# A change to a kernel

A Trainium2 kernel in Tile for eight cores. Each change is traced through the code before it is run; then its result is given, and at the end why.

## The inputs

From the reference program:

~~~python
kernel_name = 'mk_xattn_ffn_d1_seqx_r4_475a6a'
~~~

The reference program's inputs, by name, type and shape, before any split over the cores:

~~~text
x: bfloat16 [2, 512, 512]
ctx_2048: bfloat16 [2, 1024, 512]
L0_xattn_q_w: bfloat16 [512, 512]
L0_xattn_q_b: bfloat16 [512]
L0_xattn_k_w: bfloat16 [512, 512]
L0_xattn_k_b: bfloat16 [512]
L0_xattn_v_w: bfloat16 [512, 512]
L0_xattn_v_b: bfloat16 [512]
L0_xattn_k_img_w: bfloat16 [512, 512]
L0_xattn_k_img_b: bfloat16 [512]
L0_xattn_v_img_w: bfloat16 [512, 512]
L0_xattn_v_img_b: bfloat16 [512]
L0_xattn_o_w: bfloat16 [512, 512]
L0_xattn_o_b: bfloat16 [512]
L0_xattn_norm_q_w: bfloat16 [512]
L0_xattn_norm_k_w: bfloat16 [512]
L0_xattn_norm_k_img_w: bfloat16 [512]
L0_ffn_in_gamma: bfloat16 [512]
L0_ffn_in_beta: bfloat16 [512]
L0_ffn_agg_w: bfloat16 [512, 512]
L0_ffn_agg_b: bfloat16 [512]
L0_ffn_pn_gamma: bfloat16 [512]
L0_ffn_pn_beta: bfloat16 [512]
L0_ffn_d1_w: bfloat16 [512, 2048]
L0_ffn_d1_b: bfloat16 [2048]
L0_ffn_d2_w: bfloat16 [2048, 512]
L0_ffn_d2_b: bfloat16 [512]
L0_ffn_bc_w: bfloat16 [512, 512]
L0_ffn_bc_b: bfloat16 [512]
L0_ffn_gate_w: bfloat16 [512, 512]
L0_ffn_gate_b: bfloat16 [512]
L0_ffn_out_gamma: bfloat16 [512]
L0_ffn_out_beta: bfloat16 [512]
~~~

## The kernel

This version passes the check below.

~~~python
import math
import concourse.bass as bass
from concourse import mybir
from concourse.masks import make_identity
BF = mybir.dt.bfloat16
F32 = mybir.dt.float32
AF = mybir.ActivationFunctionType
ALU = mybir.AluOpType
AX = mybir.AxisListType
A8 = ("core_a", "core_b", "hbm")
A4 = ("core_b", "hbm")
def input_shard_spec():
    s = {"ctx_2048": ("core_a", None, None)}
    for n in ("q", "k", "v", "k_img", "v_img"):
        s[f"L0_xattn_{n}_w"] = (A4, None)
        s[f"L0_xattn_{n}_b"] = (A4,)
    for n in ("q", "k", "k_img"):
        s[f"L0_xattn_norm_{n}_w"] = (A4,)
    s["L0_ffn_d1_w"] = (None, A8)
    s["L0_ffn_d1_b"] = (A8,)
    s["L0_ffn_d2_w"] = (A8, None)
    return s
ERF_P = [-2.72614225801306e-10, 2.77068142495902e-08, -2.10102402082508e-06, -5.69250639462346e-05,
         -7.34990630326855e-04, -2.95459980854025e-03, -1.60960333262415e-02]
ERF_Q = [0.0, 0.0, -1.45660718464996e-05, -2.13374055278905e-04, -1.68282697438203e-03, -7.37332916720468e-03,
         -1.42647390514189e-02]
def kernel(tc, ins, outs):
    nc = tc.nc
    V, S, G, T = nc.vector, nc.scalar, nc.gpsimd, nc.tensor
    out = outs[0]
    X = lambda n: ins["L0_xattn_" + n]
    Fn = lambda n: ins["L0_ffn_" + n]
    with tc.sbuf_pool(name="sb", bufs=1) as sb, tc.psum_pool(name="psc", bufs=2) as psc, \
            tc.psum_pool(name="poz", bufs=1) as poz, tc.psum_pool(name="pm", bufs=2) as pm, tc.manual_schedule():
        _n = [0]
        def tl(shape, dt=F32, name=None):
            _n[0] += 1
            return sb.tile(shape, dt, name=(name or "t") + str(_n[0]))
        r_ss = tl([128, 8, 12], F32, "r_ss")
        r_al = tl([128, 8, 1], BF, "r_al")
        rst9 = [tl([128, 9, 8], F32, "rst9") for _ in range(4)]
        r_at = tl([128, 8, 64], BF, "r_at")
        r_fin = tl([128, 8, 512], BF, "r_fin")
        shared = [r_ss, r_al, r_at, r_fin]
        pm_i = [0]
        def bank(dt=F32):
            return pm.tile([128, 512 if dt == F32 else 1024], dt, name="m")
        with tc.collective(replica_groups=[list(range(8))], shared_outs=[t[:] for t in shared] + [t[:, 0:8, :] for t in rst9], sems=8) as cc:
            sems = list(cc.sems)
            ctx = tl([128, 8, 512], BF, "ctx")
            csrc = ins["ctx_2048"][0].rearrange("(t p) c -> p t c", p=128)
            wn = {}
            for n in ("k_img", "k", "q", "v_img", "v"):
                wn[n] = tl([128, 512], BF, "w" + n)
            vec = tl([45, 128], BF, "vec")
            row = lambda ap: ap.rearrange("(r f) -> r f", f=128)
            chunked = lambda ap: ap.rearrange("(t p) c -> p t c", p=128)
            one = lambda ap: ap.rearrange("(o f) -> o f", o=1)
            D = nc.sync.dma_start
            ident = tl([128, 128], BF, "ident")
            make_identity(nc, ident[:])
            vecK = tl([5, 128], BF, "vecK")
            vecA = tl([2, 128], BF, "vecA")
            xs = tl([128, 4, 512], BF, "xs")
            qb = tl([128, 128], BF, "qb")
            V.memset(qb[:], 0.0)
            bS = nc.sync.partition_id()
            xsrc = ins["x"][bass.ds(bS // 4, 1)].rearrange("o (t p) c -> p (o t) c", p=128)
            S.dma_start(out=wn["k_img"][:], in_=X("k_img_w")[:, :])
            S.dma_start(out=ctx[:, 0:2], in_=csrc[:, 0:2])
            D(out=xs[:, 0:2], in_=xsrc[:, 0:2])
            S.dma_start(out=wn["k"][:], in_=X("k_w")[:, :])
            D(out=xs[:, 2:4], in_=xsrc[:, 2:4])
            S.dma_start(out=ctx[:, 2:4], in_=csrc[:, 2:4])
            S.preload_act_table_set("natural_log_exp_and_others")
            G.dma_start(out=vecA[0:1, :], in_=row(X("k_b")[:]))
            G.dma_start(out=vecA[1:2, :], in_=row(X("k_img_b")[:]))
            D(out=ctx[:, 4:6], in_=csrc[:, 4:6])
            D(out=ctx[:, 6:8], in_=csrc[:, 6:8])
            D(out=wn["q"][:], in_=X("q_w")[:, :])
            D(out=wn["v_img"][:], in_=X("v_img_w")[:, :])
            D(out=wn["v"][:], in_=X("v_w")[:, :])
            G.dma_start(out=qb[0:1, :], in_=one(X("q_b")[:]))
            for r, ap in enumerate((X("norm_q_w"), X("norm_k_w"), X("norm_k_img_w"), X("v_b"), X("v_img_b"))):
                G.dma_start(out=vecK[r:r + 1, :], in_=row(ap[:]))
            own = tl([128, 4, 512], BF, "own")
            D(out=own[:], in_=chunked(X("o_w")[:, :]))
            for r, ap in ((0, Fn("d1_b")), (2, Fn("in_gamma")), (6, Fn("in_beta")), (10, Fn("agg_b")), (14, Fn("pn_gamma")),
                          (18, Fn("pn_beta")), (22, Fn("d2_b")), (26, X("o_b"))):
                k = ap.shape[0] // 128
                D(out=vec[r:r + k, :], in_=row(ap[:]))
            for b in range(2):
                D(out=vec[30 + 4 * b:34 + 4 * b, :], in_=ins["x"][b, 511, :].rearrange("(c f) -> c f", f=128))
            aggw = tl([128, 4, 512], BF, "aggw")
            D(out=aggw[:], in_=chunked(Fn("agg_w")[:, :]))
            d1 = tl([128, 4, 256], BF, "d1")
            D(out=d1[:], in_=chunked(Fn("d1_w")[:, :]))
            d2 = tl([128, 2, 512], BF, "d2")
            D(out=d2[:], in_=chunked(Fn("d2_w")[:, :]))
            rows = tl([1, 3, 512], BF, "rows")
            for i, ap in enumerate((X("o_b"), Fn("bc_b"), Fn("gate_b"))):
                D(out=rows[:, i], in_=one(ap[:]))
            bcw = tl([128, 4, 512], BF, "bcw")
            D(out=bcw[:], in_=chunked(Fn("bc_w")[:, :]))
            gw = tl([128, 4, 512], BF, "gw")
            D(out=gw[:], in_=chunked(Fn("gate_w")[:, :]))
            xres = tl([128, 512], BF, "xres")
            for b in range(2):
                D(out=xres[64 * b:64 * b + 64, :], in_=ins["x"][b, bass.ds(bS * 64, 64), :])
            og = tl([128, 512], BF, "og")
            D(out=og[:], in_=one(Fn("out_gamma")[:]).broadcast_to([128, 512]))
            ob = tl([128, 512], BF, "ob")
            D(out=ob[:], in_=one(Fn("out_beta")[:]).broadcast_to([128, 512]))
            ones = tl([128, 512], BF, "ones")
            V.memset(ones[:], 1.0)
            bV = V.partition_id()
            sq2 = tl([128, 128], F32, "sq2")
            V.memset(sq2[:], math.sqrt(2.0) / 512.0)
            onesm = tl([128, 128], BF, "onesm")
            V.memset(onesm[:], 1.0)
            V.memset(onesm[0:1, :], 0.0)
            ind = tl([128, 4], F32, "ind")
            V.memset(ind[:], 0.0)
            for h in range(4):
                V.memset(ind[32 * h:32 * h + 32, h:h + 1], 1.0)
            eps = tl([128, 2], F32, "eps")
            V.memset(eps[:, 0:1], 1e-6)
            V.memset(eps[:, 1:2], 1e-5)
            mhalf = tl([128, 2], F32, "mhalf")
            V.memset(mhalf[:], -0.5)
            onef = tl([1, 128], F32, "onef")
            V.memset(onef[:], 1.0)
            ep4 = tl([1, 16], F32, "ep4")
            V.memset(ep4[:], 0.0)
            V.memset(ep4[0:1, 2:4], 2e-6)
            sD0 = tl([128, 4, 2, 7], F32, "sD0")
            V.memset(sD0[:], 0.0)
            sC = tl([128, 4, 2, 7], F32, "sC")
            for i, v in enumerate(ERF_P):
                V.memset(sC[:, :, 0, i:i + 1], v)
            for i, v in enumerate(ERF_Q):
                V.memset(sC[:, :, 1, i:i + 1], v)
            sel = tl([2, 128], BF, "sel")
            G.memset(sel[:], 1.0)
            G.affine_select(out=sel[:], in_=sel[:], pattern=[[1, 128]], compare_op=ALU.is_ge, fill=0.0, base=0, channel_multiplier=-64)
            G.affine_select(out=sel[:], in_=sel[:], pattern=[[-1, 128]], compare_op=ALU.is_ge, fill=0.0, base=63, channel_multiplier=64)
            wps = bank()
            for _ in range(6):
                T.matmul(wps[:], ones[:, 0:128], ones[:], start=True, stop=True)
            tb = [0]
            def tbank():
                tb[0] += 1
                k = tb[0] % 4
                if k == 1:
                    return poz.tile([128, 1024], BF, name="O")
                if k == 3:
                    return poz.tile([128, 1024], BF, name="Z")
                return bank(BF)
            cpy = {"v": V.tensor_copy, "s": S.copy}
            wT = {}
            def wtrans(n, e):
                ps = tbank()
                for c in range(4):
                    T.transpose(ps[:, 128 * c:128 * c + 128], wn[n][:, 128 * c:128 * c + 128], ident[:])
                wT[n] = tl([128, 4, 128], BF, "wT" + n)
                cpy[e](wT[n][:].rearrange("p a b -> p (a b)"), ps[:, 0:512])
            ctxT = tl([128, 4, 1024], BF, "ctxT")
            def ctrans(p):
                for half in range(2):
                    ps = tbank()
                    for ci in range(2):
                        for t in range(2):
                            c = 2 * half + ci
                            T.transpose(ps[:, 256 * ci + 128 * t:256 * ci + 128 * t + 128], ctx[:, 2 * p + t, 128 * c:128 * c + 128], ident[:])
                    cpy["vs"[half]](ctxT[:, 2 * half:2 * half + 2, 256 * p:256 * p + 256], ps[:, 0:512].rearrange("p (a b) -> p a b", a=2))
            kT = tl([128, 1024], BF, "kT")
            kq = tl([128, 1024], BF, "kq")
            xn = tl([128, 4, 512], BF, "xn")
            bst = tl([128, 4, 6], F32, "bst")
            mv = tl([128, 4, 2], F32, "mv")
            lnt = tl([128, 4], F32, "lnt")
            rx = tl([128, 4], F32, "rx")
            xT = tl([128, 4, 512], BF, "xT")
            def xstats(t0):
                for t in (t0, t0 + 1):
                    V.bn_stats(bst[:, t], xs[:, t])
                for t in (t0, t0 + 1):
                    V.bn_aggr(mv[:, t], bst[:, t])
            def xnorm(t0):
                S.activation(lnt[:, t0:t0 + 2], mv[:, t0:t0 + 2, 1], AF.Ln, bias=eps[:, 1:2])
                S.activation(rx[:, t0:t0 + 2], lnt[:, t0:t0 + 2], AF.Exp, scale=-0.5)
                for t, e in ((t0, V), (t0 + 1, V)):
                    e.tensor_scalar(xn[:, t], xs[:, t], mv[:, t, 0:1], rx[:, t:t + 1], op0=ALU.subtract, op1=ALU.mult)
            def kevac(pp, lo, hi, o, bi, sq=True):
                n = hi - lo
                V.tensor_scalar(kT[:, lo:hi], pp[:, o:o + n], colA[:, bi:bi + 1], None, op0=ALU.add)
                if sq:
                    S.activation(kq[:, lo:hi], kT[:, lo:hi], AF.Square)
            vv = tl([128, 8, 128], BF, "vv")
            vim = tl([1, 128], BF, "vim")
            psV = []
            def vproj(hf):
                psV.append(psc.tile([128, 512], F32, name="sc"))
                for t in range(4 * hf, 4 * hf + 4):
                    w = "v_img" if t < 2 else "v"
                    for c in range(4):
                        T.matmul(psV[hf][:, 128 * (t % 4):128 * (t % 4) + 128], ctxT[:, c, 128 * t:128 * t + 128], wT[w][:, c], start=c == 0, stop=c == 3)
            def xbn(t):
                V.bn_stats(bst[:, t], xs[:, t])
            def xag(t0):
                for t in (t0, t0 + 1):
                    V.bn_aggr(mv[:, t], bst[:, t])
                S.activation(lnt[:, t0:t0 + 2], mv[:, t0:t0 + 2, 1], AF.Ln, bias=eps[:, 1:2])
                S.activation(rx[:, t0:t0 + 2], lnt[:, t0:t0 + 2], AF.Exp, scale=-0.5)
            def xap(t):
                V.tensor_scalar(xn[:, t], xs[:, t], mv[:, t, 0:1], rx[:, t:t + 1], op0=ALU.subtract, op1=ALU.mult)
            wtrans("k_img", "s")
            xbn(0)
            ctrans(0)
            wtrans("k", "s")
            xbn(1)
            xag(0)
            wp = psc.tile([128, 1024], F32, name="sc")
            for _ in range(5):
                T.matmul(wp[:, 0:256], ones[:, 0:128], ones[:, 0:256], start=True, stop=True)
            psv = tbank()
            T.transpose(psv[:, 0:2], vecA[:], ident[0:2, 0:2])
            colA = tl([128, 2], F32, "colA")
            V.tensor_copy(colA[:], psv[:, 0:2])
            xbn(2)
            ctrans(1)
            xbn(3)
            xag(2)
            ctrans(2)
            psA = psc.tile([128, 1024], F32, name="sc")
            for c in range(4):
                T.matmul(psA[:, 0:257], wT["k_img"][:, c], ctxT[:, c, 0:257], start=c == 0, stop=c == 3)
            kevac(psA, 0, 257, 0, 1, False)
            for c in range(4):
                T.matmul(psA[:, 512:767], wT["k"][:, c], ctxT[:, c, 257:512], start=c == 0, stop=c == 3)
            ctrans(3)
            kevac(psA, 257, 512, 512, 0, False)
            G.tensor_tensor(kq[:, 0:512], kT[:, 0:512], kT[:, 0:512], op=ALU.mult)
            wtrans("q", "s")
            wtrans("v_img", "s")
            xap(0)
            xap(1)
            psB = psc.tile([128, 512], F32, name="sc")
            for c in range(4):
                T.matmul(psB[:], wT["k"][:, c], ctxT[:, c, 512:1024], start=c == 0, stop=c == 3)
            wtrans("v", "s")
            xap(2)
            xap(3)
            V.tensor_scalar(kT[:, 512:1024], psB[:], colA[:, 0:1], None, op0=ALU.add)
            vproj(0)
            S.activation(kq[:, 512:1024], kT[:, 512:1024], AF.Square)
            for c in range(4):
                ps = tbank()
                for t in range(4):
                    T.transpose(ps[:, 128 * t:128 * t + 128], xn[:, t, 128 * c:128 * c + 128], ident[:])
                cpy["vs"[c % 2]](xT[:, c], ps[:, 0:512])
                if c == 1:
                    S.copy(vv[:, 0:4].rearrange("p a b -> p (a b)"), psV[0][:])
            vproj(1)
            psm = bank()
            for c in range(4):
                T.matmul(psm[0:1, 0:128], ctxT[:, c, 256:257], wT["v_img"][:, c], start=c == 0, stop=c == 3)
            V.tensor_copy(vim[:], psm[0:1, 0:128])
            pss = bank()
            for t in range(8):
                T.matmul(pss[:, t:t + 1], kq[:, 128 * t:128 * t + 128], ones[:, 0:1], start=True, stop=True)
            ssl = tl([128, 12], F32, "ssl")
            V.tensor_copy(ssl[:, 0:8], pss[:, 0:8])
            V.tensor_copy(vv[:, 4:8].rearrange("p a b -> p (a b)"), psV[1][:])
            psq = psc.tile([128, 1024], F32, name="sc")
            pq_ = lambda t: psq[:, 512 * (t // 2) + 128 * (t % 2):512 * (t // 2) + 128 * (t % 2) + 128]
            junk = tl([128, 512], BF, "junk")
            for t in range(4):
                o = pq_(t)
                T.matmul(o, ones[:, 0:128], qb[:], start=True, stop=False)
                for c in range(4):
                    T.matmul(o, xT[:, c, 128 * t:128 * t + 128], wT["q"][:, c], start=False, stop=c == 3)
            for t in range(4):
                S.activation(junk[:, 128 * t:128 * t + 128], pq_(t), AF.Square, accum_out=ssl[:, 8 + t:9 + t])
            n1 = cc.remote_dma_broadcast_einops(r_ss[:], ssl[:], remote_sem=sems[0], repeat="R p f -> S p R f")
            psv = bank(BF)
            T.transpose(psv[:, 0:5], vecK[:], ident[0:5, 0:5])
            colK = tl([128, 5], F32, "colK")
            V.tensor_copy(colK[:], psv[:, 0:5])
            V.memset(vv[0:1, 2, :], 0.0)
            wqk = tl([128, 2], F32, "wqk")
            for i in range(2):
                V.scalar_tensor_tensor(out=wqk[:, i:i + 1], in0=colK[:, 0:1], scalar=1.0 / math.sqrt(32.0), in1=colK[:, 1 + i:2 + i],
                                       op0=ALU.mult, op1=ALU.mult)
            indw = tl([128, 2, 4], F32, "indw")
            for i in range(2):
                V.tensor_scalar(indw[:, i], ind[:], wqk[:, i:i + 1], None, op0=ALU.mult)
            qbd = tl([128, 4], BF, "qbd")
            qbi = tl([128, 4], BF, "qbi")
            vb = tl([128, 1], F32, "vb")
            V.tensor_tensor(vb[:], colK[:, 3:4], colK[:, 4:5], op=ALU.add)
            oT = tl([128, 4, 512], BF, "oT")
            for c in range(4):
                ps = tbank()
                for t in range(4):
                    T.transpose(ps[:, 128 * t:128 * t + 128], own[:, t, 128 * c:128 * c + 128], ident[:])
                cpy["vs"[c % 2]](oT[:, c], ps[:, 0:512])
            cc.wait_inc(sems[0], n1, acquire=[r_ss[:]])
            sst = tl([128, 12], F32, "sst")
            V.reduce_sum(sst[:], r_ss[:, bass.ds((bV // 4) * 4, 4), :].rearrange("p r t -> p t r"), axis=AX.X)
            rl = tl([128, 12], F32, "rl")
            rs = tl([128, 12], F32, "rs")
            S.activation(rl[:], sst[:], AF.Ln, scale=1.0 / 512.0, bias=eps[:, 0:1])
            S.activation(rs[:], rl[:], AF.Exp, scale=-0.5)
            qs = tl([128, 4, 128], BF, "qs")
            V.tensor_tensor(qs[:].rearrange("p (a t) d -> p a t d", a=2), psq[:].rearrange("p (a t d) -> p a t d", a=2, d=128)[:, :, 0:2, :],
                            rs[:, 8:12].rearrange("p (a t) -> p a t", a=2).unsqueeze(3).broadcast_to([128, 2, 2, 128]), op=ALU.mult)
            psT = tbank()
            for t in range(4):
                T.transpose(psT[:, 128 * t:128 * t + 128], qs[:, t], ident[:])
            qT = tl([128, 512], BF, "qT")
            V.tensor_copy(qT[:], psT[:, 0:512])
            qm = tl([128, 4, 512], BF, "qm")
            qmi = tl([128, 4, 512], BF, "qmi")
            V.tensor_scalar(qbd[:], indw[:, 0], qT[:, 511:512], None, op0=ALU.mult)
            V.tensor_scalar(qbi[:], indw[:, 1], qT[:, 511:512], None, op0=ALU.mult)
            for h in range(4):
                V.tensor_scalar(qm[:, h], qT[:], indw[:, 0, h:h + 1], None, op0=ALU.mult)
            psO = {}
            aT = {}
            P = {}
            def scores(t, hp):
                ps = psc.tile([128, 1024], F32, name="sc")
                for i in range(2):
                    T.matmul(ps[:, 512 * i:512 * i + 512], kT[:, 128 * t:128 * t + 128], (qmi if t < 2 else qm)[:, 2 * hp + i, :], start=True, stop=True)
                if t == 2:
                    for i in range(2):
                        T.matmul(ps[0:1, 512 * i:512 * i + 512], kT[:, 256:257], qmi[:, 2 * hp + i, :], start=True, stop=True)
                p = tl([128, 1024], BF, "P")
                P[t, hp] = p
                return ps, p
            def expo(t, ps, p):
                S.activation(p[:], ps[:], AF.Exp, scale=rs[:, t:t + 1])
            def av(t, a, first, last, zz):
                if first and zz == 0:
                    psO[a] = (poz.tile([128, 512], F32, name="O"), poz.tile([128, 512], F32, name="Z"))
                d = psO[a][zz]
                for h in range(4):
                    p = P[t, h // 2][:, 512 * (h % 2):512 * (h % 2) + 512]
                    hs = slice(32 * h, 32 * h + 32)
                    if t == 2 and a == 0:
                        l, rr = (ones[0:1, 0:32] if zz else vim[0:1, hs]), p[0:1, :]
                    elif zz:
                        l, rr = (onesm if t == 2 else ones)[:, 0:32], p
                    else:
                        l, rr = vv[:, t, hs], p
                    T.matmul(d[hs, :], l, rr, start=first, stop=last, tile_position=(0, 32 * h), skip_group_check=True)
            def norm(a):
                o, z = psO[a]
                lz = tl([128, 512], F32, "lz")
                S.activation(lz[:], z[:], AF.Ln)
                S.activation(lz[:], lz[:], AF.Exp, scale=-1.0)
                res = tl([128, 512], F32, "aT")
                V.tensor_tensor(res[:], o[:], lz[:], op=ALU.mult)
                aT[a] = res
            bc8 = lambda a: a.unsqueeze(1).broadcast_to([128, 4, 2])
            gcol = lambda i: cols[:, i:i + 4].unsqueeze(2).broadcast_to([128, 4, 2])
            sqt = [tl([128, 4, 2, 2], F32, "sqt") for _ in range(2)]
            cols = tl([128, 45], F32, "cols")
            cs = tl([128, 2], F32, "cs")
            b1 = tl([128, 2], F32, "b1")
            bcs = tl([2, 512], BF, "bcs")
            rsq2 = math.sqrt(0.5)
            def fin_stats(sq, e_mm=True):
                V.scalar_tensor_tensor(out=sq[:, :, 1, :], in0=sq[:, :, 0, :], scalar=math.sqrt(2.0), in1=sq[:, :, 0, :], op0=ALU.mult, op1=ALU.mult)
            def stat_mm(sq):
                ps = bank()
                T.matmul(ps[:, 0:16], onef[:], ep4[:], start=True, stop=False)
                T.matmul(ps[:, 0:16], sq2[:], sq[:].rearrange("p c k b -> p (c k b)"), start=False, stop=True)
                return ps
            def var_of(ps):
                m4 = tl([128, 4], F32, "m4")
                var = tl([128, 2], F32, "var")
                V.reduce_sum(m4[:], ps[:, 0:16].rearrange("p (c k) -> p k c", c=4), axis=AX.X)
                for b in range(2):
                    V.scalar_tensor_tensor(out=var[:, b:b + 1], in0=m4[:, b:b + 1], scalar=m4[:, b:b + 1], in1=m4[:, 2 + b:3 + b],
                                           op0=ALU.mult, op1=ALU.subtract, reverse1=True)
                return m4, var
            def chain():
                psl = bank()
                for t in range(2, 8):
                    T.matmul(psl[:, 4 * t:4 * t + 4], kT[:, 128 * t:128 * t + 128], qbd[:], start=True, stop=True)
                for t in range(2):
                    T.matmul(psl[:, 4 * t:4 * t + 4], kT[:, 128 * t:128 * t + 128], qbi[:], start=True, stop=True)
                T.matmul(psl[0:1, 8:12], kT[:, 256:257], qbi[:], start=True, stop=True)
                sl = tl([128, 8, 4], F32, "sl")
                V.tensor_tensor(sl[:], psl[:, 0:32].rearrange("p (t h) -> p t h", h=4), rs[:, 0:8].unsqueeze(2).broadcast_to([128, 8, 4]), op=ALU.mult)
                pl = tl([128, 8, 4], BF, "pl")
                S.activation(pl[:], sl[:], AF.Exp)
                for h in range(4):
                    V.tensor_scalar(qmi[:, h], qT[:], indw[:, 1, h:h + 1], None, op0=ALU.mult)
                yield 0.0
                psa = bank()
                seqs = {0: [(0, 0), (1, 0), (2, 1)], 1: [(2, 2), (3, 0), (4, 0), (5, 0), (6, 0), (7, 0)]}
                for z in (1, 0):
                    for a in range(2):
                        ts = seqs[a]
                        for i, (t, m) in enumerate(ts):
                            st, sp = i == 0, i == len(ts) - 1
                            o = psa[:, 8 * z + 4 * a:8 * z + 4 * a + 4]
                            if m == 1:
                                T.matmul(o, ones[0:1, 0:128] if z else vim[:], pl[0:1, t, :], start=st, stop=sp)
                            else:
                                T.matmul(o, (onesm[:] if m == 2 else ones[:, 0:128]) if z else vv[:, t, :], pl[:, t, :], start=st, stop=sp)
                rz = tl([128, 2, 4], F32, "rz")
                rzf = rz[:].rearrange("p a h -> p (a h)")
                V.reciprocal(rzf, psa[:, 8:16])
                V.tensor_tensor(rz[:], rz[:], ind[:].unsqueeze(1).broadcast_to([128, 2, 4]), op=ALU.mult)
                V.tensor_tensor(rzf, psa[:, 0:8], rzf, op=ALU.mult)
                al0 = tl([128, 1], F32, "al0")
                V.reduce_sum(al0[:], rzf, axis=AX.X)
                al = tl([128, 1], BF, "al")
                V.tensor_tensor(al[:], al0[:], vb[:], op=ALU.add)
                n2 = cc.remote_dma_broadcast_einops(r_al[:], al[:], remote_sem=sems[1], repeat="R p f -> S p R f")
                yield 0.2
                psv = bank(BF)
                T.transpose(psv[:, 0:38], vec[0:38, :], ident[0:38, 0:38])
                V.tensor_copy(cols[:, 0:38], psv[:, 0:38])
                base = tl([128, 4, 2], F32, "base")
                V.tensor_tensor(base[:], cols[:, 30:38].rearrange("p (b c) -> p c b", c=4), gcol(26), op=ALU.add)
                yield 1.2
                cc.wait_inc(sems[1], n2, acquire=[r_al[:]])
                ps = bank()
                for oc in range(4):
                    for j in range(4):
                        T.matmul(ps[:, 2 * oc:2 * oc + 2], oT[:, j, 128 * oc:128 * oc + 128],
                                 r_al[:].rearrange("p (b j) o -> p j (b o)", j=4)[:, j, :], start=j == 0, stop=j == 3)
                sq = sqt[0]
                V.tensor_tensor(sq[:, :, 0, :], ps[:, 0:8].rearrange("p (c b) -> p c b", b=2), base[:], op=ALU.add)
                fin_stats(sq)
                yield 0.8
                ps = stat_mm(sq)
                m4, var = var_of(ps)
                w = tl([128, 2], F32, "w")
                V.tensor_scalar(w[:], var[:], 0.5 * (1 + 1e-6), 1e-11 - 1e-6 * (1 + 1e-6), op0=ALU.mult, op1=ALU.add)
                V.tensor_scalar(w[:], w[:], 1e-11, None, op0=ALU.max)
                r = tl([128, 2], F32, "r")
                G.tensor_tensor(r[:], w[:], mhalf[:], op=ALU.pow)
                m = tl([128, 2], F32, "m")
                V.tensor_scalar(m[:], m4[:, 0:2], rsq2, None, op0=ALU.mult)
                y = tl([128, 4, 2], F32, "y")
                V.tensor_tensor(y[:], sq[:, :, 0, :], bc8(m[:]), op=ALU.subtract)
                V.tensor_tensor(y[:], y[:], gcol(2), op=ALU.mult)
                yb = tl([128, 4, 2], BF, "yb")
                V.tensor_tensor(y[:], y[:], bc8(r[:]), op=ALU.mult)
                V.tensor_tensor(yb[:], y[:], gcol(6), op=ALU.add)
                gb = tl([128, 4, 2], BF, "gb")
                V.tensor_copy(gb[:], cols[:, 14:22].rearrange("p (g c) -> p c g", c=4))
                yield 2.6
                pf = bank()
                for hc in range(2):
                    for c in range(4):
                        T.matmul(pf[:, 2 * hc:2 * hc + 2], d1[:, c, 128 * hc:128 * hc + 128], gb[:, c, :], start=c == 0, stop=c == 3)
                ps = bank()
                for oc in range(4):
                    for c in range(4):
                        T.matmul(ps[:, 2 * oc:2 * oc + 2], aggw[:, c, 128 * oc:128 * oc + 128], yb[:, c, :], start=c == 0, stop=c == 3)
                V.tensor_scalar(cs[:], pf[:, 0:4].rearrange("p (h g) -> p g h", g=2)[:, 0], rsq2, None, op0=ALU.mult)
                V.tensor_tensor(b1[:], pf[:, 0:4].rearrange("p (h g) -> p g h", g=2)[:, 1], cols[:, 0:2], op=ALU.add)
                V.tensor_scalar(b1[:], b1[:], rsq2, None, op0=ALU.mult)
                sq = sqt[1]
                V.tensor_tensor(sq[:, :, 0, :], ps[:, 0:8].rearrange("p (c b) -> p c b", b=2), gcol(10), op=ALU.add)
                for s in range(4):
                    tg = tl([128, 4, 2], BF, "tg")
                    fin_stats(sq)
                    V.tensor_tensor(tg[:], sq[:, :, 0, :], gcol(14), op=ALU.mult)
                    yield 0.9 if s == 0 else 0.5
                    ps = stat_mm(sq)
                    pd = bank()
                    for hc in range(2):
                        for c in range(4):
                            T.matmul(pd[:, 2 * hc:2 * hc + 2], d1[:, c, 128 * hc:128 * hc + 128], tg[:, c, :], start=c == 0, stop=c == 3)
                    m4, var = var_of(ps)
                    r = tl([128, 2], F32, "r")
                    G.tensor_tensor(r[:], var[:], mhalf[:], op=ALU.pow)
                    pd3 = pd[:, 0:4].rearrange("p (h b) -> p h b", b=2)
                    pre = tl([128, 2, 2], F32, "pre")
                    for b in range(2):
                        V.scalar_tensor_tensor(out=pre[:, :, b], in0=cs[:], scalar=m4[:, b:b + 1], in1=pd3[:, :, b],
                                               op0=ALU.mult, op1=ALU.subtract, reverse1=True)
                    nxt = rst9[s]
                    V.tensor_tensor(nxt[:, 8, :].rearrange("p (c b) -> p c b", b=2), sq[:, :, 0, :], gcol(22), op=ALU.add)
                    zs = tl([128, 2, 2], F32, "zs")
                    for b in range(2):
                        V.scalar_tensor_tensor(out=zs[:, :, b], in0=pre[:, :, b], scalar=r[:, b:b + 1], in1=b1[:], op0=ALU.mult, op1=ALU.add)
                    zf = zs[:].rearrange("p h b -> p (h b)")
                    zc = tl([128, 4], F32, "zc")
                    V.tensor_scalar(zc[:], zf, 4.0, -4.0, op0=ALU.min, op1=ALU.max)
                    zcb = zc[:].unsqueeze(2).unsqueeze(3).broadcast_to([128, 4, 2, 6])
                    V.tensor_tensor(sD0[:, :, :, 1:7], zcb, zcb, op=ALU.mult)
                    zh = tl([128, 4], F32, "zh")
                    V.tensor_scalar(zh[:], zf, rsq2, None, op0=ALU.mult)
                    pq = tl([128, 4, 2, 7], F32, "pq")
                    fl = lambda a: a.rearrange("p a b c -> p (a b c)")
                    V.tensor_tensor_scan(fl(pq[:]), fl(sD0[:]), fl(sC[:]), 0.0, op0=ALU.mult, op1=ALU.add)
                    rq = tl([128, 4], F32, "rq")
                    V.reciprocal(rq[:], pq[:, :, 1, 6])
                    u = tl([128, 4], F32, "u")
                    V.tensor_tensor(u[:], zc[:], pq[:, :, 0, 6], op=ALU.mult)
                    V.tensor_tensor(u[:], u[:], rq[:], op=ALU.mult)
                    gl = tl([128, 2, 2], BF, "gl")
                    V.scalar_tensor_tensor(out=gl[:].rearrange("p h b -> p (h b)"), in0=u[:], scalar=1.0, in1=zh[:], op0=ALU.add, op1=ALU.mult)
                    yield 3.4
                    ps = bank()
                    for oc in range(4):
                        for hc in range(2):
                            T.matmul(ps[:, 2 * oc:2 * oc + 2], d2[:, hc, 128 * oc:128 * oc + 128], gl[:, hc, :], start=hc == 0, stop=hc == 1)
                    o = tl([128, 8], F32, "po")
                    V.tensor_copy(o[:], ps[:, 0:8])
                    n = cc.remote_dma_broadcast_einops(nxt[:, 0:8, :], o[:], remote_sem=sems[2 + s], repeat="R p f -> S p R f")
                    yield 1.6
                    cc.wait_inc(sems[2 + s], n, acquire=[nxt[:]])
                    sq = sqt[s % 2]
                    V.reduce_sum(sq[:, :, 0, :], nxt[:].rearrange("p r (c b) -> p c b r", b=2), axis=AX.X)
                thb = tl([128, 4, 2], BF, "thb")
                V.tensor_copy(thb[:], sq[:, :, 0, :])
                yield 0.4
                ps = bank()
                T.matmul(ps[0:2, :], ones[0:1, 0:2], rows[:, 1], start=True, stop=False)
                for c in range(4):
                    T.matmul(ps[0:2, :], thb[:, c, :], bcw[:, c], start=False, stop=c == 3)
                V.tensor_copy(bcs[:], ps[0:2, :])
            def rowstats(src, e):
                st = tl([128, 6], F32, "st")
                V.bn_stats(st[:], src)
                m = tl([128, 2], F32, "m")
                V.bn_aggr(m[:], st[:])
                r = tl([128, 1], F32, "r")
                V.tensor_scalar(r[:], m[:, 1:2], e, None, op0=ALU.add)
                r2 = tl([128, 1], F32, "r")
                G.tensor_tensor(r2[:], r[:], mhalf[:, 0:1], op=ALU.pow)
                return m, r2
            ep = {}
            def bulk():
                units = [(t, hp) for t in (3, 4, 5, 6, 7, 2, 0, 1) for hp in range(2)]
                pend = []
                for (t, hp) in units:
                    ps, p = scores(t, hp)
                    expo(t, ps, p)
                    if pend:
                        pend.pop(0)()
                    if hp == 1:
                        if t == 2:
                            def f1(z):
                                av(2, 1, False, True, z)
                            def f2():
                                f1(1)
                                norm(1)
                            pend += [lambda: f1(0), f2]
                            pend += [lambda: (av(2, 0, True, False, 0), av(2, 0, True, False, 1))]
                        elif t < 2:
                            pend += [lambda t=t: av(t, 0, False, t == 1, 0), lambda t=t: av(t, 0, False, t == 1, 1)]
                        else:
                            pend += [lambda t=t: av(t, 1, t == 3, False, 0), lambda t=t: av(t, 1, t == 3, False, 1)]
                    yield 1.05
                for f in pend:
                    f()
                norm(0)
                S.preload_act_table_set("sigmoid_and_others")
                V.tensor_tensor(aT[0][:], aT[0][:], aT[1][:], op=ALU.add)
                at = tl([128, 512], BF, "at")
                V.tensor_scalar(at[:], aT[0][:], vb[:], None, op0=ALU.add)
                n7 = cc.remote_dma_broadcast_einops(r_at[:], at[:].rearrange("p (s f) -> p s f", s=8), remote_sem=sems[6], rearrange="R p S f -> S p R f")
                x1 = psc.tile([128, 512], F32, name="sc")
                ep["x1"] = x1
                for b in range(2):
                    T.matmul(x1[64 * b:64 * b + 64, :], ident[:, 64 * b:64 * b + 64], xres[:], start=True, stop=False,
                             tile_position=(0, 64 * b), skip_group_check=True)
                for b in range(2):
                    T.matmul(x1[64 * b:64 * b + 64, :], ones[0:1, 0:64], rows[:, 0], start=False, stop=False,
                             tile_position=(0, 64 * b), skip_group_check=True)
                yield 3.5
                cc.wait_inc(sems[6], n7, acquire=[r_at[:]])
                for j in range(4):
                    for b in range(2):
                        T.matmul(x1[64 * b:64 * b + 64, :], r_at[:, 4 * b + j, :], oT[:, j], start=False, stop=j == 3,
                                 tile_position=(0, 64 * b), skip_group_check=True)
                m, r = rowstats(x1[:], 1e-5)
                y = tl([128, 512], BF, "y")
                V.tensor_scalar(y[:], x1[:], m[:, 0:1], r[:], op0=ALU.subtract, op1=ALU.mult)
                ep["y"] = y
                yield 3.5
                ps = poz.tile([128, 1024], BF, name="O")
                for c in range(4):
                    T.transpose(ps[:, 128 * c:128 * c + 128], y[:, 128 * c:128 * c + 128], ident[:])
                yT = tl([128, 4, 128], BF, "yT")
                S.copy(yT[:].rearrange("p a b -> p (a b)"), ps[:, 0:512])
                yield 1.0
                pg = poz.tile([128, 512], F32, name="Z")
                T.matmul(pg[:], ones[0:1, 0:128], rows[:, 2], start=True, stop=False)
                for c in range(4):
                    T.matmul(pg[:], yT[:, c], gw[:, c], start=False, stop=c == 3)
                gt = tl([128, 512], F32, "gt")
                S.activation(gt[:], pg[:], AF.Sigmoid)
                ep["gt"] = gt
            ga, gb_ = chain(), bulk()
            ta, tb_ = 0.0, 0.6
            ea = eb = False
            while not (ea and eb):
                if not ea and (eb or ta <= tb_):
                    try:
                        ta += next(ga)
                    except StopIteration:
                        ea = True
                else:
                    try:
                        tb_ += next(gb_)
                    except StopIteration:
                        eb = True
            x1, y, gt = ep["x1"], ep["y"], ep["gt"]
            pb = psc.tile([128, 512], F32, name="sc")
            T.matmul(pb[:], sel[:], bcs[:], start=True, stop=True)
            V.tensor_tensor(gt[:], gt[:], pb[:], op=ALU.mult)
            V.tensor_tensor(gt[:], gt[:], y[:], op=ALU.add)
            m, r = rowstats(gt[:], 1e-6)
            V.tensor_scalar(gt[:], gt[:], m[:, 0:1], r[:], op0=ALU.subtract, op1=ALU.mult)
            V.tensor_tensor(gt[:], gt[:], og[:], op=ALU.mult)
            V.tensor_tensor(gt[:], gt[:], ob[:], op=ALU.add)
            fin = tl([128, 512], BF, "fin")
            V.tensor_tensor(fin[:], gt[:], x1[:], op=ALU.add)
            n8 = cc.remote_dma_broadcast_einops(r_fin[:], fin[:], remote_sem=sems[7], repeat="R p f -> S p R f")
            cc.wait_inc(sems[7], n8, acquire=[r_fin[:]])
        for b in range(2):
            (nc.sync if b else S).dma_start(out=out[b].rearrange("(r p) f -> p r f", p=64), in_=r_fin[64 * b:64 * b + 64])
~~~

## The check

Each version is built for the chip and then run in the instruction-level simulator with its race detector on. The run must end, and the outputs must be finite and agree with the reference within bounds. A version can fail by a data race, a semaphore race, a deadlock, NaN or inf, wrong values, a read of memory that it has not written, or a refusal by the build. The simulator fills memory that was never written with NaN and refuses most reads of bytes that still belong to an earlier tile. Tile gives a tile its slot at its first write; tiles of one tag take their slots in the order in which the code first writes them, while other ready work may be reordered; a deadlock over slots is found when the kernel is built.

## Change 1, to the kernel above

~~~diff
--- before.py
+++ after.py
@@ -214,6 +214,9 @@
                 S.activation(rx[:, t0:t0 + 2], lnt[:, t0:t0 + 2], AF.Exp, scale=-0.5)
             def xap(t):
                 V.tensor_scalar(xn[:, t], xs[:, t], mv[:, t, 0:1], rx[:, t:t + 1], op0=ALU.subtract, op1=ALU.mult)
+            def warm(ps, k):
+                for _ in range(k):
+                    T.matmul(ps[:, 0:256], ones[:, 0:128], ones[:, 0:256], start=True, stop=True)
             wtrans("k_img", "s")
             xbn(0)
             ctrans(0)
@@ -305,6 +308,7 @@
                 for t in range(4):
                     T.transpose(ps[:, 128 * t:128 * t + 128], own[:, t, 128 * c:128 * c + 128], ident[:])
                 cpy["vs"[c % 2]](oT[:, c], ps[:, 0:512])
+            warm(psc.tile([128, 1024], F32, name="sc"), 12)
             cc.wait_inc(sems[0], n1, acquire=[r_ss[:]])
             sst = tl([128, 12], F32, "sst")
             V.reduce_sum(sst[:], r_ss[:, bass.ds((bV // 4) * 4, 4), :].rearrange("p r t -> p t r"), axis=AX.X)
@@ -316,6 +320,7 @@
             V.tensor_tensor(qs[:].rearrange("p (a t) d -> p a t d", a=2), psq[:].rearrange("p (a t d) -> p a t d", a=2, d=128)[:, :, 0:2, :],
                             rs[:, 8:12].rearrange("p (a t) -> p a t", a=2).unsqueeze(3).broadcast_to([128, 2, 2, 128]), op=ALU.mult)
             psT = tbank()
+            warm(poz.tile([128, 512], F32, name="O"), 6)
             for t in range(4):
                 T.transpose(psT[:, 128 * t:128 * t + 128], qs[:, t], ident[:])
             qT = tl([128, 512], BF, "qT")
@@ -331,6 +336,7 @@
             P = {}
             def scores(t, hp):
                 ps = psc.tile([128, 1024], F32, name="sc")
+                warm(ps, 1)
                 for i in range(2):
                     T.matmul(ps[:, 512 * i:512 * i + 512], kT[:, 128 * t:128 * t + 128], (qmi if t < 2 else qm)[:, 2 * hp + i, :], start=True, stop=True)
                 if t == 2:
@@ -355,6 +361,20 @@
                     else:
                         l, rr = vv[:, t, hs], p
                     T.matmul(d[hs, :], l, rr, start=first, stop=last, tile_position=(0, 32 * h), skip_group_check=True)
+            lazy = []
+            def norm_img():
+                o, z = psO[0]
+                oc = tl([128, 512], F32, "oc")
+                zc_ = tl([128, 512], F32, "zc_")
+                V.tensor_copy(oc[:], o[:])
+                V.tensor_copy(zc_[:], z[:])
+                res = tl([128, 512], F32, "aT")
+                def part(q):
+                    c = slice(128 * q, 128 * q + 128)
+                    V.reciprocal(zc_[:, c], zc_[:, c])
+                    V.tensor_tensor(res[:, c], oc[:, c], zc_[:, c], op=ALU.mult)
+                lazy.extend(lambda q=q: part(q) for q in range(4))
+                aT[0] = res
             def norm(a):
                 o, z = psO[a]
                 lz = tl([128, 512], F32, "lz")
@@ -399,7 +419,7 @@
                 S.activation(pl[:], sl[:], AF.Exp)
                 for h in range(4):
                     V.tensor_scalar(qmi[:, h], qT[:], indw[:, 1, h:h + 1], None, op0=ALU.mult)
-                yield 0.0
+                yield 1.25
                 psa = bank()
                 seqs = {0: [(0, 0), (1, 0), (2, 1)], 1: [(2, 2), (3, 0), (4, 0), (5, 0), (6, 0), (7, 0)]}
                 for z in (1, 0):
@@ -422,13 +442,13 @@
                 al = tl([128, 1], BF, "al")
                 V.tensor_tensor(al[:], al0[:], vb[:], op=ALU.add)
                 n2 = cc.remote_dma_broadcast_einops(r_al[:], al[:], remote_sem=sems[1], repeat="R p f -> S p R f")
-                yield 0.2
+                yield 0.3
                 psv = bank(BF)
                 T.transpose(psv[:, 0:38], vec[0:38, :], ident[0:38, 0:38])
                 V.tensor_copy(cols[:, 0:38], psv[:, 0:38])
                 base = tl([128, 4, 2], F32, "base")
                 V.tensor_tensor(base[:], cols[:, 30:38].rearrange("p (b c) -> p c b", c=4), gcol(26), op=ALU.add)
-                yield 1.2
+                yield 2.6
                 cc.wait_inc(sems[1], n2, acquire=[r_al[:]])
                 ps = bank()
                 for oc in range(4):
@@ -438,7 +458,7 @@
                 sq = sqt[0]
                 V.tensor_tensor(sq[:, :, 0, :], ps[:, 0:8].rearrange("p (c b) -> p c b", b=2), base[:], op=ALU.add)
                 fin_stats(sq)
-                yield 0.8
+                yield 0.9
                 ps = stat_mm(sq)
                 m4, var = var_of(ps)
                 w = tl([128, 2], F32, "w")
@@ -456,7 +476,7 @@
                 V.tensor_tensor(yb[:], y[:], gcol(6), op=ALU.add)
                 gb = tl([128, 4, 2], BF, "gb")
                 V.tensor_copy(gb[:], cols[:, 14:22].rearrange("p (g c) -> p c g", c=4))
-                yield 2.6
+                yield 2.5
                 pf = bank()
                 for hc in range(2):
                     for c in range(4):
@@ -474,7 +494,7 @@
                     tg = tl([128, 4, 2], BF, "tg")
                     fin_stats(sq)
                     V.tensor_tensor(tg[:], sq[:, :, 0, :], gcol(14), op=ALU.mult)
-                    yield 0.9 if s == 0 else 0.5
+                    yield 1.1 if s == 0 else 0.5
                     ps = stat_mm(sq)
                     pd = bank()
                     for hc in range(2):
@@ -518,7 +538,9 @@
                     o = tl([128, 8], F32, "po")
                     V.tensor_copy(o[:], ps[:, 0:8])
                     n = cc.remote_dma_broadcast_einops(nxt[:, 0:8, :], o[:], remote_sem=sems[2 + s], repeat="R p f -> S p R f")
-                    yield 1.6
+                    for _ in range(min(1 + (s == 2), len(lazy))):
+                        lazy.pop(0)()
+                    yield 1.8
                     cc.wait_inc(sems[2 + s], n, acquire=[nxt[:]])
                     sq = sqt[s % 2]
                     V.reduce_sum(sq[:, :, 0, :], nxt[:].rearrange("p r (c b) -> p c b r", b=2), axis=AX.X)
@@ -542,7 +564,7 @@
                 return m, r2
             ep = {}
             def bulk():
-                units = [(t, hp) for t in (3, 4, 5, 6, 7, 2, 0, 1) for hp in range(2)]
+                units = [(t, hp) for t in range(8) for hp in range(2)]
                 pend = []
                 for (t, hp) in units:
                     ps, p = scores(t, hp)
@@ -550,22 +572,20 @@
                     if pend:
                         pend.pop(0)()
                     if hp == 1:
-                        if t == 2:
-                            def f1(z):
-                                av(2, 1, False, True, z)
-                            def f2():
-                                f1(1)
-                                norm(1)
-                            pend += [lambda: f1(0), f2]
-                            pend += [lambda: (av(2, 0, True, False, 0), av(2, 0, True, False, 1))]
-                        elif t < 2:
-                            pend += [lambda t=t: av(t, 0, False, t == 1, 0), lambda t=t: av(t, 0, False, t == 1, 1)]
+                        if t < 2:
+                            pend += [lambda t=t: av(t, 0, t == 0, False, 0), lambda t=t: av(t, 0, t == 0, False, 1)]
+                        elif t == 2:
+                            pend += [lambda: (av(2, 0, False, True, 0), av(2, 0, False, True, 1), norm_img()), lambda: None,
+                                     lambda: av(2, 1, True, False, 0), lambda: (av(2, 1, False, False, 1) if False else av(2, 1, True, False, 1))]
                         else:
-                            pend += [lambda t=t: av(t, 1, t == 3, False, 0), lambda t=t: av(t, 1, t == 3, False, 1)]
-                    yield 1.05
+                            pend += [lambda t=t: av(t, 1, False, t == 7, 0), lambda t=t: av(t, 1, False, t == 7, 1)]
+                    yield 1.02
                 for f in pend:
                     f()
-                norm(0)
+                for f in lazy:
+                    f()
+                lazy.clear()
+                norm(1)
                 S.preload_act_table_set("sigmoid_and_others")
                 V.tensor_tensor(aT[0][:], aT[0][:], aT[1][:], op=ALU.add)
                 at = tl([128, 512], BF, "at")
~~~

### Trace

1. Hunks in order.
- `warm(ps, k)`: k matmuls into `ps[:, 0:256]`, operands `ones`.
- `warm(psc.tile(...), 12)`: a new tile of tag "sc" ahead of the `sems[0]` wait.
- `warm(poz.tile(..."O"), 6)`: a new "O" tile between `psT = tbank()` and its transposes.
- `warm(ps, 1)` in `scores`: touches each score tile first.
- `lazy`, `norm_img`: new SBUF tiles `oc`, `zc_` and `res`; deferred quarters.
- `chain` yields: changed weights, plus `lazy.pop(0)()` after each of the four sends.
- `bulk`: units now run 0..7; new `pend` lists; tail flushes `lazy`, then `norm(1)`.

2. Is the first warm tile able to get a slot? The "sc" tiles in order are `wp`, `psA`, `psB`, `psV[0]`, `psV[1]`, `psq`, then the warm tile, with two slots. `psq` must stay live until `qs`. `psV[1]` is last read by `V.tensor_copy(vv[:, 4:8]..., psV[1][:])`, which stands before the `psq` matmuls. Its slot is therefore free when that copy ends, and nothing the copy needs lies behind the warm matmuls. The next "sc" tile is the first score tile; the warm tile has no reader and ends with its 12th matmul, and `psq` ends with `qs`, earlier in the code. Each slot is 4 KiB, two banks, so warm and `psq` never share a bank, and the ScalarE Square reads of `psq` meet no warm write.

3. Which tag does `psT` hold? The `tbank` calls: `k_img` 1; `ctrans(0)` 2-3; `k` 4; `psv` 5; `ctrans(1)` 6-7; `ctrans(2)` 8-9; `ctrans(3)` 10-11; `q`, `v_img`, `v` 12-14; the `xT` loop 15-18; the `oT` loop 19-22; `psT` is 23. 23 % 4 = 3 gives "Z". The warm tile takes "O", last used by call 21, which `oT` copied out at c=2. With one buffer per tag there is no conflict: the warm "O" is finished before `psO[0]` is first written, and "Z" is released by `V.tensor_copy(qT[:], psT[:, 0:512])`.

4. Does `warm(ps, 1)` spoil the scores? It writes columns 0:256 with start and stop. The score matmul i=0 then writes 0:512 with `start=True`, and i=1 writes 512:1024. The Trainium skill's PSUM page says that a `first_mm` matmul overwrites what it writes and clears the bits of the bank, and that matmuls complete in program order. No warm product survives; `expo` reads all 1024 columns after them. `ones` was memset long before, and its [128,128] and [128,256] views are bf16 SBUF operands.

5. Are `qmi` and `qm` written before unit (0,0)? Units 0 and 1 now come first and read `qmi`. The driver starts with ta=0.0, tb_=0.6, so `chain` goes first. Its first segment writes `qmi[:, h]` for h=0..3 before `yield 1.25`. Only then, with ta=1.25 above 0.6, does `bulk` start. `qm` is written before either generator exists. The new order would be unsafe if `bulk` led, but `ta <= tb_` settles it.

6. The `pend` queue by hand. Unit (0,0) and (0,1) pop nothing; (0,1) appends av(0,0,True) for z=0 and z=1. (1,0) pops z=0, allocating both `psO[0]` tiles; (1,1) pops z=1 and appends t=1. (2,0) and (2,1) pop those, and (2,1) appends four. (3,0) pops `av(2, 0, False, True, ...)` twice and `norm_img()`; (3,1) pops `None` and appends t=3. (4,0) pops av(2,1,True,False,0), allocating `psO[1]`; (4,1) pops its z=1. (5,0) pops t=3. A middle trip, (6,0), pops t=4; (7,0) pops t=5, and (7,1) pops its z=1 and appends t=7. The tail runs t=6 and then t=7 with `last` true. Within each half, every tile/z pair occurs once, starting with `first` and ending with `last`.

7. Are the accumulation groups sound? For a=0, t=0 starts four heads on four quadrants of one bank, `d[32h:32h+32]`; a start clears only its own quadrant. t=1 and t=2 add. The t=2 matmul has K=1 with `vim[0:1, hs]` and `p[0:1, :]`, now last rather than first; addition does not care. For the image row, `ps[0:1]` was overwritten with the `qmi` product of column 256. For a=1, t=2 starts with `vv[:, 2, hs]`, whose row 0 was memset to zero, and `onesm`, whose row 0 is zero too. So 257 image and 767 text tokens are summed as before. Do the K=1 and K=128 matmuls count as different row tiles in one bank? Both start at row 0, so both occupy row group 0 and are not disjoint row tiles running side by side.

8. Does `psO[1]` overwrite `psO[0]` before it is consumed? `norm_img` emits `V.tensor_copy(oc[:], o[:])` and the copy of `z` in unit (3,0); the first write of the new "O" comes in (4,0). Tile makes that write wait for the release of the old tile, and the copies depend only on earlier matmuls. The later reciprocals read `zc_` in SBUF, not PSUM, so the deferral holds no bank.

9. Do the four `lazy` parts run exactly once, before the sum? `q=q` binds each quarter, 0:128 up to 384:512. The chain pops a part as it runs it, `min(..., len(lazy))` yields zero trips when the list is empty, and the tail runs what remains and clears it. All precede `V.tensor_tensor(aT[0][:], aT[0][:], aT[1][:], ...)`. That covers all 512 columns of `res`. A part cannot appear before `norm_img` filled `oc` and `zc_`, as only `norm_img` extends the list. The denominators are sums of exponentials, never zero. Operands are F32, start at partition 0 and lie in SBUF, so VectorE accepts them without a quadrant mismatch.

10. Do the yields break the chain? They only reorder emission. Each chain `bank()` tile is consumed in its own segment, so the two "m" slots are not held across a yield. Every `wait_inc` still follows its own send in the code, identically on all cores, so code order itself is an order in which every wait is met. The "sc" slot kept by `x1` blocks nothing but one of two, and `pb` takes the other. The final "O" and "Z" tiles follow `norm(1)`.

11. Table sets and space. `norm(1)` uses Ln and Exp before the sigmoid preload; the chain's only Exp, `pl`, is in its first segment. SBUF changes by one 2 KiB tile net: `oc` and `zc_` in, one `lz` out.

12. Weighing. No fault was found. The riskiest access is the reuse of the single "O" and "Z" buffers for `psO[1]` while half 0's normalisation is deferred; the copies `V.tensor_copy(oc[:], o[:])` and `V.tensor_copy(zc_[:], z[:])` close it. The second risk, `qmi` read by the first unit, is closed by `ta <= tb_`. The forecast is a pass.

Verdict before the run: it passes the check (chance of passing: 88 in 100).

### Result

The version passed the check.

## Why change 1 passed

A near version read memory that it had not written, or went out of bounds:

~~~text
concourse.bass_interp.WorkerFailure: Worker process crashed during simulation: 1 (exit code 1), 2 (exit code 1), 3 (exit code 1), 4 (exit code 1), 5 (exit code 1), 6 (exit code 1), 7 (exit code 1), 8 (exit code 1)
Worker 1 raised RuntimeError: Attempt to read data for sbuf tensor aT104_747 (id: 109) accessed memory that's uninitialized
(The other workers' errors are in this exception's `raised`, and on stderr.)
~~~

From that version to this one:

~~~diff
--- before.py
+++ after.py
@@ -539,4 +539,6 @@
                     V.tensor_copy(o[:], ps[:, 0:8])
                     n = cc.remote_dma_broadcast_einops(nxt[:, 0:8, :], o[:], remote_sem=sems[2 + s], repeat="R p f -> S p R f")
+                    for _ in range(min(1 + (s == 2), len(lazy))):
+                        lazy.pop(0)()
                     yield 1.8
                     cc.wait_inc(sems[2 + s], n, acquire=[nxt[:]])
@@ -581,4 +583,7 @@
                 for f in pend:
                     f()
+                for f in lazy:
+                    f()
+                lazy.clear()
                 norm(1)
                 S.preload_act_table_set("sigmoid_and_others")
~~~

The place where this could most easily have broken is `aT[0]`. `norm_img` copies the two PSUM sums to SBUF and takes the tile `res`, but writes none of it. The only writers ahead of the sum are the four `part(q)` closures in `lazy`. The reader is `V.tensor_tensor(aT[0][:], aT[0][:], aT[1][:], op=ALU.add)`, over all 512 columns.

The near version had `norm_img` and the list, but neither loop that calls its entries. Its message says an `aT` tensor was read uninitialized, and that sum is the first line that reads either `aT` tile; `norm(1)` writes all of its own. The rule comes from the message and the code: a tile must be written before VectorE reads it.

Here both loops run the closures. By the yield weights, chain reaches its s=0 send at 12.05, while unit (3,0), which fills the list, is emitted at 6.72. So one quarter is popped there. Chain's next send would come at 17.75, but bulk stands at 16.92 after 16 units, so its tail goes first. `for f in lazy:` then runs the other three quarters before the sum.

By that count the tail loop alone would cover the tile; the pops alone would leave three quarters unwritten (neither not-combined version was run, so both are not run). What the near version would sum on a chip is not shown here (not run).

The trace in hindsight. The forecast was right. Step 9 decided it: it found that the four parts cover 0:128 up to 384:512, that chain's pops and the tail flush share them, and that all come before the sum. It did not count how many go where; the weights give one in chain and three in the tail. Step 12 ranks the "O" and "Z" reuse as riskiest, while the near run broke on the unwritten `aT`, which step 9 had closed. The pass settles the warm tiles' slots, when the kernel is built, and, for the simulator only, the K=1 matmuls of step 7. No step rested on left-out lines.

To carry over. When a change turns a tile's writes into deferred closures, find every place that calls them and count, by the interleaving of the generators, that all have run before the first line that reads the whole tile.
